# A change to a kernel

A Trainium2 kernel in raw Bass. Each change is traced through the code before it is run; then its result is given, and at the end why.

## The inputs

The reference program's inputs, by name, type and shape:

~~~text
L0_attn_x: float32 [4, 1024, 256]
L0_attn_Wq: float32 [256, 256]
L0_attn_Wk: float32 [256, 256]
L0_attn_Wv: float32 [256, 256]
L0_attn_Wf1: float32 [256, 32]
L0_attn_Wf2: float32 [32, 256]
L0_attn_Wbeta: float32 [256, 8]
L0_attn_Wog1: float32 [256, 32]
L0_attn_Wog2: float32 [32, 256]
L0_attn_norm_w: float32 [256]
L0_attn_Wo: float32 [256, 256]
L0_ffn_w1: float32 [8, 1024, 256]
L0_ffn_w2: float32 [8, 256, 512]
L0_ffn_router_w: float32 [8, 256]
~~~

## The kernel

This version passes the check below. Parts that the changes do not touch are left out, as marked.

~~~python
import numpy as np
from contextlib import ExitStack
import concourse.bass as bass
from concourse import mybir
F32 = mybir.dt.float32
I32 = mybir.dt.int32
U32 = mybir.dt.uint32
ALU = mybir.AluOpType
ACT = mybir.ActivationFunctionType
AX = mybir.AxisListType
P = 128
BATCH, SEQ, DIM = 4, 1024, 256
TOKENS = BATCH * SEQ
KCH = DIM // P
EXPERTS, INNER, TOPK = 8, 512, 2
# ... lines 16 to 18 left out
SLOTS = TOKENS * TOPK // P + EXPERTS - 1
# ... lines 20 to 23 left out
XS_SPARE = EXPERTS * ROOM
XS_ROWS = XS_SPARE + SPARE_TILES * P
XW = DIM + 4
YS_ROWS = TOPK * TOKENS + (EXPERTS + SPARE_TILES) * P
GROUPS = 4
GT = TOKENS // P // GROUPS
HEADS, HD = 8, 32
HQ = P // HD
CHAINS = (HEADS // HQ) * BATCH
RANK = 32
EPS = 1e-6
CT = 16
SUB = 2 * CT
UN = 16
PT = CT * UN
PASSES = SEQ // PT
GS = CT + 1
LEVELS = (8, 4, 2, 1)
LW, RW = 16, 24
COARSE = 2
# ... lines 44 to 47 left out
FE = sum(f[3] * f[4] * f[5] for f in FINE)
# ... lines 49 to 52 left out
HS = 33 * SUB
# ... lines 54 to 61 left out
        def _(sp):
            for x in runs[0::3]:
                sp.sem_clear(x)
        @block.scalar
        def _(act):
            for x in runs[1::3]:
                act.sem_clear(x)
        @block.vector
        def _(dve):
            for x in runs[2::3]:
                dve.sem_clear(x)
def ffn_constants():
# ... lines 74 to 78 left out
    row = np.concatenate([
# ... lines 80 to 91 left out
        self.lower, self.ones, self.row, self.part, self.next = (lasting[n] for n in ("lower", "ones", "row", "part", "next"))
        self.rows = [sb(f"rows{i}", [P, GT, XW]) for i in range(buffers)]
        self.slot_u = [sb(f"slot_u{i}", [P, TOPK, GT], U32) for i in range(buffers)]
        self.stats, self.xt = sb("stats", [P, GT, 6]), [sb(f"xt{i}", [P, KCH, P]) for i in range(2)]
# ... lines 96 to 192 left out
        before = r.p_c[0][:, 0:GT * EXPERTS].rearrange("p (i e) -> p i e", e=EXPERTS)
# ... lines 194 to 250 left out
        pool.indirect_dma_start(xs, bass.IndirectOffsetOnAxis(ap=self.slot_u[b][:, c, i:i + 1], axis=0),
                                self.rows[b][:, i, :], None).then_inc(s_scat, 16)
class Table:
# ... lines 254 to 264 left out
    def vector(self, dve, r, tb):
# ... lines 266 to 268 left out
        done, tile_f = tb("done", [P, SLOTS, EXPERTS]), tb("tile_f", [P, SLOTS])
# ... lines 270 to 287 left out
    def tails(self, sp, empty, xs, s):
        sp.wait_ge(self.s_zero, 2)
        sp.wait_ge(self.s_tail, 1)
        for e in range(EXPERTS):
            row = sp.value_load(self.tail[0:1, e:e + 1], min_val=0, max_val=XS_SPARE - P)
# ... lines 293 to 296 left out
def ffn_first(nc, tag, x_in, a, xs, ys, pool_sems):
    with ExitStack() as ctx:
        sems = []
        def sb(name, shape, dt=F32, at=ctx):
            return at.enter_context(nc.sbuf_tensor(f"{tag}_{name}", shape, dt))
        def sem(name):
            sems.append(ctx.enter_context(nc.semaphore(f"{tag}_{name}")))
            return sems[-1]
        psum = [ctx.enter_context(nc.psum_tensor(f"{tag}_bank{i}", [P, 512], F32)) for i in range(8)]
# ... lines 306 to 319 left out
                def _(sp):
                    for g in range(GROUPS):
                        for b in range(BATCH):
                            sp.dma_start(x[g][:, 2 * b:2 * b + 2, :], x_in[b * SEQ + g * PT:b * SEQ + (g + 1) * PT, :].rearrange("(i p) d -> p i d", p=P)).then_inc(s_x[g], 16)
                        if g == 0:
                            sp.dma_start(ident[:, :], a["ident"]).then_inc(s_cst, 16)
                            sp.dma_start(rw[:, :, :], a["rwt"]).then_inc(s_cst, 16)
                            Routing.load(sp, lasting, a, s_cst)
                    sp.wait_ge(table.s_zero, 2)
                    spare_rows(sp, empty, xs, s_init)
                    wts.load(sp, a, range(EXPERTS))
                    table.tails(sp, empty, xs, s_init)
                    sp.wait_ge(s_init, 16 * (SPARE_TILES + EXPERTS))
                @block.vector
                def _(dve):
                    dve.wait_ge(s_cst, 16 * 6)
                    r.link(dve, Routing.start(dve, lasting))
                    for g in range(GROUPS + 1):
                        if g < GROUPS:
                            dve.wait_ge(s_x[g], 16 * BATCH)
                            for i in range(GT):
                                r.stats_vector(dve, x[g], i)
                            r.moments_vector(dve, g)
                        if g > 0:
                            r.logits_vector(dve, g - 1)
                        if g < GROUPS:
                            r.norm_vector(dve, g, x[g])
                        if g > 0:
                            r.choose_vector(dve, g - 1)
                    table.vector(dve, r, rb)
                @block.scalar
                def _(act):
                    for g in range(GROUPS + 1):
                        if g < GROUPS:
                            r.std_scalar(act, g)
                        if g > 0:
                            r.choose_scalar(act, g - 1)
                        if g < GROUPS:
                            r.turn_scalar(act, g)
                @block.tensor
                def _(pe):
                    pe.wait_ge(s_cst, 16 * 6)
                    for g in range(GROUPS + 1):
                        if g > 0:
                            r.count_tensor(pe, g - 1)
                        if g < GROUPS:
                            r.gate_tensor(pe, g)
                @block.gpsimd
                def _(pool):
                    pool.wait_ge(s_cst, 16 * 6)
                    table.empty(pool, empty, r.part[:, 0:1])
                    for g in range(GROUPS):
                        pool.wait_ge(r.s_rows, g + 1)
                        for i in range(GT):
                            for c in range(TOPK):
                                r.scatter(pool, g, i, c, xs, pool_sems["scat"])
                    pool.wait_ge(pool_sems["scat"], 16 * TOPK * GT * GROUPS)
        experts(nc, ctx, sb, sem, psum, a, ident, table, wts, EXPERTS, xs, ys, pool_sems)
        clear(nc, sems)
def ffn_second(nc, tag, a, table, x_in, x_out, xs, ys, pool_sems):
    with ExitStack() as ctx:
        sems = []
        def sb(name, shape, dt=F32, at=ctx):
            return at.enter_context(nc.sbuf_tensor(f"{tag}_{name}", shape, dt))
        def sem(name):
            sems.append(ctx.enter_context(nc.semaphore(f"{tag}_{name}")))
            return sems[-1]
        psum = [ctx.enter_context(nc.psum_tensor(f"{tag}_bank{i}", [P, 512], F32)) for i in range(8)]
# ... lines 388 to 403 left out
def experts(nc, ctx, sb, sem, psum, a, ident, table, wts, loaded, xs, ys, pool_sems, residual=None):
    rows = [sb(f"tile{i}", [P, XW]) for i in range(2)]
# ... lines 406 to 410 left out
    first, weight, place_f = ([sb(f"{n}{i}", [P, 1]) for i in range(2)] for n in ("first", "weight", "place_f"))
    s_out = [pool_sems["out0"], pool_sems["out1"]]
# ... lines 413 to 423 left out
    with nc.Block() as block:
        @block.sync
        def _(sp):
# ... lines 427 to 442 left out
            if residual is not None:
                src, dst, s_dst = residual
                for g in range(GROUPS):
                    sp.dma_start(dst[:, g * GT:(g + 1) * GT, :], token_rows(src, g * GT * P, GT)).then_inc(s_dst, 16)
# ... lines 447 to 451 left out
        def _(pe):
# ... lines 453 to 459 left out
            def up(m, b, e, half):
# ... lines 461 to 470 left out
                t.then_inc(s_g if half == 0 else s_u, 1)
# ... lines 472 to 487 left out
            def step(j, b, last=False):
                m = 2 * j + b
                lead = isinstance(m, int) and m == 0
                if not last:
                    turn_rows(m + 1, j + (b == 1), 1 - b)
                e = expert(m)
                up(m, b, e, 0)
                if not lead:
                    turn_act(m - 1, 1 - b)
                up(m, b, e, 1)
                if not lead:
                    down(m - 1, 1 - b, expert(m - 1))
# ... lines 500 to 510 left out
        def _(act):
            def step(m, b):
                act.wait_ge(s_xT, m + 1)
                if not early(m):
                    act.wait_ge(s_u, m - 1)
                act.copy(rowsT[b][:, :], p_x[b]).then_inc(s_xTs, 1)
                act.wait_ge(s_g, m + 1)
                if not early(m):
                    act.wait_ge(s_aT, m - 1)
                act.activation(gate[b][:, :], p_g[b][:, :], ACT.Silu).then_inc(s_silu, 1)
            for b in range(2):
                step(b, b)
            with act.Fori(1, PAIRS) as j:
                for b in range(2):
                    step(2 * j + b, b)
            step(SLOTS - 1, 0)
        @block.vector
        def _(dve):
            def meta(m, j, b):
# ... lines 530 to 532 left out
                dve.tensor_tensor(first[b][:, :], rows[b][:, DIM + 3:DIM + 4], table.tab_f[:, bass.ds(m, 1)], ALU.is_equal).then_inc(s_first, 1)
# ... lines 534 to 546 left out
            def step(m, j, b, last=False):
                dve.wait_ge(s_silu, m + 1)
                dve.wait_ge(s_u, m + 1)
                dve.tensor_tensor(gate[b][:, :], gate[b][:, :], p_u[b][:, :], ALU.mult).then_inc(s_act, 1)
                if not (isinstance(m, int) and m == 0):
                    weigh(m - 1, j if b == 1 else j - 1, 1 - b)
                if not last:
                    meta(m + 1, j + (b == 1), 1 - b)
                dve.wait_ge(s_aT, m + 1)
                if not early(m):
                    dve.wait_ge(s_y, m - 1)
                dve.tensor_copy(actT[b][:, :], p_t[b][:, :]).then_inc(s_aTs, 1)
# ... lines 559 to 569 left out
        def _(pool):
            def step(m, b):
                pool.wait_ge(s_ys, m + 1)
                pool.sem_inc(s_go, 1)
                pool.indirect_dma_start(ys, bass.IndirectOffsetOnAxis(ap=place[b][:, 0:1], axis=0), yout[b][:, :], None).then_inc(s_out[b], 16)
            for b in range(2):
                step(b, b)
            with pool.Fori(1, PAIRS) as j:
                for b in range(2):
                    step(2 * j + b, b)
            step(SLOTS - 1, 0)
            for b in range(2):
                pool.wait_ge(s_out[b], 16 * (PAIRS + 1 - b))
def combine(nc, sb, sem, x, s_x, x_out, ys):
    y0, y1 = ([sb(f"{n}{g}", [P, GT, DIM]) for g in range(GROUPS)] for n in ("y0", "y1"))
    s_y, s_half, s_sum, s_st = [sem(f"ys{g}") for g in range(GROUPS)], sem("half"), sem("sum"), sem("st")
    with nc.Block() as block:
        @block.sync
        def _(sp):
            for g in range(GROUPS):
                for dst, first in ((y0, 0), (y1, TOKENS)):
                    sp.dma_start(dst[g][:, :, :], token_rows(ys, first + g * GT * P, GT)).then_inc(s_y[g], 16)
            for g in range(GROUPS):
                sp.wait_ge(s_sum, g + 1)
                sp.dma_start(token_rows(x_out, g * GT * P, GT), x[:, g * GT:(g + 1) * GT, :]).then_inc(s_st, 16)
            sp.wait_ge(s_st, 16 * GROUPS)
        @block.vector
        def _(dve):
            dve.wait_ge(s_x, 16 * GROUPS)
            for g in range(GROUPS):
                mine = x[:, g * GT:(g + 1) * GT, :]
                dve.wait_ge(s_y[g], 32)
                dve.tensor_tensor(mine, mine, y0[g][:, :, :], ALU.add).then_inc(s_half, 1)
                dve.wait_ge(s_half, g + 1)
                dve.tensor_tensor(mine, mine, y1[g][:, :, :], ALU.add).then_inc(s_sum, 1)
# ... lines 605 to 616 left out
def attn(nc, x_in, x1, x2, xs, ys, w, t_scr, f_scr, table, pool_sems):
    cst = w
    with ExitStack() as ctx:
        def last(name, shape, dt=F32):
            return ctx.enter_context(nc.sbuf_tensor(f"at_{name}", shape, dt))
        kept = []
        psum = [ctx.enter_context(nc.psum_tensor(f"at_bank{i}", [P, 512], F32)) for i in range(8)]
# ... lines 624 to 631 left out
        k, q, kb, v, gt = (last(n, [P, CHAINS, PT]) for n in ("k", "q", "kb", "v", "gt"))
        eg, ek = last("eg", [P, CHAINS, UN * GS]), last("ek", [P, CHAINS, UN * GS])
        lf = ek
        S = last("S", [P, CHAINS, HD])
        ta = last("ta", [P, UN, CHAINS, SUB + CT])
        for n in ("w", "init", "half", "x1", "stat", "st", "in0", "in1"):
            kept.append(ctx.enter_context(nc.semaphore(f"at_{n}")))
        s_w, s_init, s_half, s_x1, s_stat, s_st, *s_x = kept
        begin = ctx.enter_context(ExitStack())
        first_rows = {n: begin.enter_context(nc.sbuf_tensor(f"begin_{n}", [P, BATCH * PT // P, DIM], F32)) for n in ("xa", "ya", "yb")}
        first_rows["stats"] = begin.enter_context(nc.sbuf_tensor("begin_stats", [P, BATCH * PT // P, 6], F32))
        with nc.Block() as block:
            @block.sync
            def _(sp):
                for b in range(BATCH):
                    for n, src, row in (("xa", x_in, 0), ("ya", ys, 0), ("yb", ys, TOKENS)):
                        sp.dma_start(first_rows[n][:, 2 * b:2 * b + 2, :], token_rows(src, row + b * SEQ, PT // P)).then_inc(s_x[b // 2], 16)
                for dst, src in ((wq, "wq"), (wk, "wk"), (wv, "wv"), (wo, "wo"), (wcat, "wcat"), (rw, "rwt")):
                    sp.dma_start(dst[:, :, :], w[src]).then_inc(s_w, 16)
# ... lines 651 to 654 left out
                for dst, src in ((ident, "ident"), (headsum, "headsum"), (headcol, "headcol")):
                    sp.dma_start(dst[:, :], cst[src]).then_inc(s_w, 16)
                Routing.load(sp, lasting, cst, s_w)
                for b in range(BATCH):
                    sp.wait_ge(s_x1, b // 2 + 1)
                    sp.dma_start(token_rows(x1, b * SEQ, PT // P), first_rows["xa"][:, 2 * b:2 * b + 2, :]).then_inc(s_st, 16)
                sp.wait_ge(s_st, 16 * BATCH)
            @block.vector
            def _(dve):
# ... lines 664 to 669 left out
                xa, ya, yb, stats = (first_rows[n] for n in ("xa", "ya", "yb", "stats"))
                for h in range(2):
                    t = slice(h * BATCH * PT // P // 2, (h + 1) * BATCH * PT // P // 2)
                    dve.wait_ge(s_x[h], 16 * 3 * BATCH // 2)
                    dve.tensor_tensor(xa[:, t, :], xa[:, t, :], ya[:, t, :], ALU.add).then_inc(s_half, 1)
                    dve.wait_ge(s_half, h + 1)
                    dve.tensor_tensor(xa[:, t, :], xa[:, t, :], yb[:, t, :], ALU.add).then_inc(s_x1, 1)
                    dve.wait_ge(s_x1, h + 1)
                    for i in range(t.start, t.stop):
                        dve.bn_stats(stats[:, i, :], xa[:, i, :]).then_inc(s_stat, 1)
# ... lines 680 to 685 left out
        env = locals()
        def emission(tag):
            scope, sems = ExitStack(), []
            def sb(name, shape, dt=F32, at=scope):
                return at.enter_context(nc.sbuf_tensor(f"{tag}_{name}", shape, dt))
            def sem(name):
                sems.append(scope.enter_context(nc.semaphore(f"{tag}_{name}")))
                return sems[-1]
# ... lines 694 to 712 stand in the diff
        scope, sb, sem, sems = emission("begin")
        with scope:
            between(nc, sb, sem, psum, None, 0, env, {"o": None, "xr": None, **first_rows}, routing)
            clear(nc, sems)
        begin.close()
        with nc.Fori(0, PASSES - 1) as s:
            one("pass", s, s + 1)
        one("end", PASSES - 1, None)
        clear(nc, kept)
# ... lines 722 to 728 stand in the diff
    NKQV = 12
    EARLY = 2
    QUARTERS = [(g, c) for g in range(2) for c in range(2)]
    def both(t, g, c):
        return t[:, g * BATCH + 2 * c:g * BATCH + 2 * c + 2, :].rearrange("p c t -> p (c t)")
    def rows(t, n, b, first=0):
        return t[bass.ds(first + b * SEQ + n * PT, PT), :].rearrange("(i p) d -> p i d", p=P)
    with ExitStack() as scope:
        def tb(name, shape, dt=F32):
            return sb(name, shape, dt, at=scope)
        mean, var, rstd, dm = (tb(n, [P, NT]) for n in ("mean", "var", "rstd", "dm"))
        xT = tb("xT", [P, KCH, BATCH * PT])
        fg = tb("fg", [FG, BATCH * PT])
        th, sqy, ry, rn = ([tb(f"{n}{i}", [P, 512]) for i in range(2)] for n in ("th", "sqy", "ry", "rn"))
        sqk, lg = ([tb(f"{n}{i}", [P, 512]) for i in range(4)] for n in ("sqk", "lg"))
        xn = ya
        s_st = sem("st")
# ... lines 746 to 750 left out
        s_sq, s_ss, s_n1, s_n2, s_kn, s_bb, s_kb = (sem(n) for n in ("sq", "ss", "n1", "n2", "kn", "bb", "kb"))
        r = None
        if ends:
            r = routing(lambda n, sh, dt=F32: sb("r_" + n, sh, dt, at=scope), sem, [psum[i] for i in (0, 1, 2, 2, 3, 0)])
            if not begins:
                empty = tb("empty", [P, EXPERTS + SPARE_TILES, XW])
        with nc.Block() as block:
            @block.sync
            def _(sp):
                stores = 0
                if ends:
                    for b in range(BATCH):
                        sp.wait_ge(s_out, 2 * b + 2)
                        sp.dma_start(rows(x2, prev, b), xr[:, 2 * b:2 * b + 2, :]).then_inc(s_st, 16)
                        stores += 16
                if not begins:
                    table.tails(sp, empty, xs, s_st)
                    stores += 16 * EXPERTS
                if stores:
                    sp.wait_ge(s_st, stores)
            @block.gpsimd
            def _(pool):
                if ends:
                    for j, (g, c) in enumerate(QUARTERS):
                        pool.wait_ge(s_y, j + 1)
                        if j >= 2:
                            pool.wait_ge(s_ssy, j - 1)
                        pool.tensor_tensor(sqy[j % 2][:, :], both(o, g, c), both(o, g, c), ALU.mult).then_inc(s_sqy, 1)
                if begins:
                    for j, (g, c) in enumerate(QUARTERS):
                        pool.wait_ge(s_ev, j + 1)
                        pool.tensor_tensor(sqk[j][:, :], both(k, g, c), both(k, g, c), ALU.mult).then_inc(s_sq, 1)
                if ends:
                    if not begins:
                        table.empty(pool, empty, r.part[:, 0:1])
                    pool.wait_ge(r.s_rows, 1)
                    for i in range(GT):
                        for c in range(TOPK):
                            r.scatter(pool, 0, i, c, xs, pool_sems["scat"])
                    pool.wait_ge(pool_sems["scat"], (prev + 1) * (16 * TOPK * GT))
            @block.tensor
            def _(pe):
# ... lines 793 to 817 left out
                if begins:
                    pe.wait_ge(s_xt, NT)
# ... lines 820 to 830 left out
                if ends:
                    pe.wait_ge(s_yn, 4)
                    for i in range(NT):
                        b, half = i // 2, i % 2
# ... lines 835 to 862 left out
            def _(act):
# ... lines 864 to 874 left out
                def turn(i):
                    act.wait_ge(s_tr, i + 1)
                    act.copy(xT[:, :, i * P:(i + 1) * P], psum[i % 2][:, 0:DIM].rearrange("p (k t) -> p k t", k=KCH)).then_inc(s_xt, 1)
# ... lines 878 to 935 left out
            def _(dve):
# ... lines 937 to 980 left out
                if ends:
                    for i in range(NT + 1):
                        if i < NT:
                            dve.wait_ge(s_wo, i + 1)
                            dve.tensor_tensor(xr[:, i, :], xr[:, i, :], psum[2 + i % 2][:, 0:DIM], ALU.add).then_inc(s_out, 1)
# ... lines 986 to 991 left out
                    r.norm_vector(dve, 0, xr)
# ... lines 993 to 995 left out
                if begins:
                    for j in range(EARLY):
                        silu(j)
                if ends:
                    r.logits_vector(dve, 0)
                    r.choose_vector(dve, 0, (lambda: [silu(j) for j in range(EARLY, EARLY + 4)]) if begins else None)
                if begins:
# ... lines 1003 to 1006 left out
                    for j, (g, c) in enumerate(QUARTERS):
                        dve.wait_ge(s_n2, j + 1)
                        dve.tensor_tensor(both(k, g, c), both(k, g, c), rn[j % 2][:, :], ALU.mult).then_inc(s_kn, 1)
                        dve.wait_ge(s_kn, j + 1)
                        dve.wait_ge(s_bb, j + 1)
# ... lines 1012 to 1018 stand in the diff
    with ExitStack() as outer:
        a_sb = sb("a_sb", [P, NG, COARSE * RW], at=outer)
        fine = sb("fine", [P, HQ * FE], at=outer)
        s_tk, s_tst = sem("tk"), [sem(f"tst{i}") for i in range(2)]
        tsum = [sb(f"tsum{i}", [3 * HD, PT], at=outer) for i in range(2)]
        fsum = [sb(f"fsum{i}", [P, 2, PIECE], at=outer) for i in range(2)]
        STORES = 3 + HQ
        tk = sb("tk", [P, 3 * HQ, CT], at=outer)
        def regroup(sp, c):
            sp.wait_ge(s_tst[c % 2], 16 * STORES * (c // 2 + 1))
            for _, _, first, nb, nx, ny in FINE:
                size = nb * nx * ny
                sp.dma_start(fine[c * UN:(c + 1) * UN, HQ * first:HQ * (first + size)].rearrange("u (h x) -> u h x", h=HQ),
                             f_scr[c, :, UN * first:UN * (first + size)].rearrange("h (u x) -> u h x", u=UN)).then_inc(s_tk, 16)
            sp.dma_start(tk[c * UN:(c + 1) * UN, :, :], t_scr[c].rearrange("k (u t) -> u k t", t=CT)).then_inc(s_tk, 16)
        with ExitStack() as scope:
            def tb(name, shape):
                return sb(name, shape, at=scope)
            E = [tb(f"E{i}", [P, E_OFF[-1]]) for i in range(2)]
            gx = [tb(f"gx{i}", [P, UN * GS]) for i in range(2)]
            fd = [tb(f"fd{i}", [P, PT]) for i in range(2)]
# ... lines 1040 to 1055 left out
            def e_out(b, l, side):
                T = LEVELS[l]
                v = E[b][:, E_OFF[l]:E_OFF[l + 1]].rearrange("p (u m z e) -> p u m z e", m=8 // T, z=2, e=T + 1)
                return v[:, :, :, side, :]
            def e_keys(b, l, side):
                T = LEVELS[l]
                nb = 8 // T
                row = 2 * (T + 1)
                return bass.AP(tensor=E[b], offset=E_OFF[l] + side * (T + 1),
                               ap=[[E_OFF[-1], P], [nb * row, UN], [row, nb], [1, T], [1, 2]])
            def products(eng, b, of_q):
                for l, q, first, nb, nx, ny in FINE:
                    if q == of_q:
                        n, src = UN * nb, (f_keys, f_query)[q][b]
# ... lines 1070 to 1076 left out
            with nc.Block() as block:
                @block.vector
                def _(dve):
                    def decay(c, b, first):
# ... lines 1081 to 1094 left out
                        dve.tensor_tensor(one(ek, c).rearrange("p a (u s) -> p (a u) s", s=GS),
                                          g17[:, :, CT:GS].to_broadcast([P, UN, GS]), g17, ALU.subtract).then_inc(s_sub, 1)
# ... lines 1097 to 1155 left out
                def _(act):
                    def exps(c, b, first):
# ... lines 1158 to 1164 left out
                        act.activation(one(ek, c), one(ek, c), ACT.Exp).then_inc(s_exp, 1)
                    def evac(c, b, stored):
                        for half in range(2):
                            act.wait_ge(s_A, 2 * c + half + 1)
                            act.copy(a_sb[:, bass.ds(c * UN + half * UN // 2, UN // 2), :].rearrange("p u c -> p (u c)"),
                                     psum[2 * b + half][:, 0:UN // 2 * COARSE * RW]).then_inc(s_Ae[2 * b + half], 1)
# ... lines 1171 to 1189 left out
                def _(pe):
                    def step(j, b, first):
# ... lines 1192 to 1194 left out
                        for half in range(2):
                            if not first:
                                pe.wait_ge(s_Ae[2 * b + half], j)
                            pe.sem_inc(s_go, 1)
# ... lines 1199 to 1211 left out
                        for kind in range(3):
                            pe.matmul(psum[4 + b][kind * HD:kind * HD + HD, 0:PT], headcol[:, :], prod[b][:, kind, :], start=True, stop=True)
# ... lines 1214 to 1219 left out
                    with pe.Fori(1, CHAINS // 2) as j:
# ... lines 1221 to 1223 left out
                def _(sp):
                    for c in range(CHAINS):
                        if c > 0:
                            regroup(sp, c - 1)
                        sp.wait_ge(s_tse, c + 1)
                        for kind in range(3):
                            sp.dma_start(t_scr[c, HQ * kind:HQ * kind + HQ, :], tsum[c % 2][kind * HD:kind * HD + HQ, :]).then_inc(s_tst[c % 2], 16)
# ... lines 1231 to 1238 stand in the diff
    ng, tm = tb("ng", [P, HQ * HS]), tb("tm", [P, HQ * HS])
    aq = tb("aq", [P, CT, HQ, SUB])
    zz, pr = tb("zz", [P, HQ * CT * CT]), tb("pr", [P, 3, HQ * CT * CT])
    s_zero, s_one, s_tp, s_ev, s_fine = sem("zero"), sem("one"), sem("tp"), sem("gev"), sem("fine")
    s_diag, s_aq, s_tc, s_bk, s_bke = sem("diag"), sem("aq"), sem("tc"), sem("bk"), sem("bke")
    s_inv = sem("inv")
    KEYS, GROUPS = 4 * COARSE, 6 * COARSE
# ... lines 1246 to 1251 left out
    tc = a_sb[:, :, :].rearrange("p g c -> p (g c)")[:, 0:SUB * HQ * SUB].rearrange("p (j h i) -> p j h i", j=SUB, h=HQ)
    def place(n):
        return (COARSE - 1 - n // 4, n % 4) if n < KEYS else (COARSE - 1 - (n - KEYS) // 2, 4 + n % 2)
    def runs(n):
        level, gq = place(n)
        T = LEVELS[level]
# ... lines 1258 to 1269 left out
        _, _, first, nb, nx, ny = f
        return bass.AP(tensor=fine, offset=HQ * first + h * nb * nx * ny, ap=[[HQ * FE, P], [nx * ny, nh * nb], [1, ny], [ny, nx]])
    def inverse(eng):
        n = [0]
        def step(ins):
            n[0] += 1
            ins.then_inc(s_inv, 1)
            if n[0] > 1:
                eng.wait_ge(s_inv, n[0] - 1)
        for size, m in enumerate(SIZES):
# ... lines 1280 to 1301 left out
            def zmult(x):
                kk = m - 1 - x
                dst = z if x == 0 else pv[x % 3]
                return eng.tensor_tensor(dst[:, :, :, 0:kk + 1], blk(ng, m, m, kk, kk + 1, di=0), blk(tm, kk, m, 0, kk + 1, dj=0), ALU.mult)
# ... lines 1306 to 1308 left out
            def xmult(kk):
                rows = m - kk
                out = blk(tm, m, m, 0, m) if kk == 0 else pv[kk % 3][:, :, 0:rows, :]
                return eng.tensor_tensor(out, blk(tm, m + kk, rows, m + kk, m, di=0), z[:, :, kk:kk + 1, :].to_broadcast([P, blocks, rows, m]), ALU.mult)
            def xadd(kk):
                rows = m - kk
                out = blk(tm, m + kk, rows, 0, m)
                return eng.tensor_tensor(out, out, pv[kk % 3][:, :, 0:rows, :], ALU.add)
            product(zmult, zadd)
            product(xmult, xadd)
        assert n[0] == STEPS
    with nc.Block() as block:
# ... lines 1321 to 1326 stand in the diff
                if n >= 8:
                    pe.wait_ge(s_ev, n - 7)
                for cc in range(4):
                    col = place(n)[0] * RW + 4 * place(n)[1] + cc
                    t = pe.transpose(psum[n % 8][:, cc * P:(cc + 1) * P], a_sb[:, :, col], ident[:, :])
                t.then_inc(s_tp, 1)
            for n in range(12):
# ... lines 1334 to 1344 left out
                for cc in range(4):
                    src = aq[:, 4 * n + cc, :, :] if n < 4 else tc[:, 4 * (n - 4) + cc, :, :]
                    t = pe.transpose(psum[n % 8][:, cc * P:(cc + 1) * P], src.rearrange("p h i -> p (h i)"), ident[:, :])
                t.then_inc(s_bk, 1)
        @block.scalar
        def _(act):
            def zeros(shape):
                return bass.AP(tensor=mask, offset=0, ap=[[UN * GS, P]] + [[0, n] for n in shape])
            def rest():
                for m in (1,) + SIZES:
                    blocks = HQ * SUB // (2 * m)
                    dst = bass.AP(tensor=tm, offset=m, ap=[[HQ * HS, P], [2 * m * (SUB + 1), blocks], [SUB, m], [1, m]])
                    act.copy(dst, zeros((blocks, m, m))).then_inc(s_zero, 1)
                act.copy(aq[:, :, :, :], zeros((CT, HQ, SUB))).then_inc(s_zero, 1)
                act.wait_ge(s_zero, len(SIZES) + 2)
                act.wait_ge(s_tk, 16 * (1 + len(FINE)) * CHAINS)
                for x in range(2):
                    dst = bass.AP(tensor=aq, offset=x, ap=[[HQ * CT * SUB, P], [SUB, HQ], [HQ * SUB + 2, CT]])
                    act.copy(dst, tk[:, (1 + x) * HQ:(2 + x) * HQ, :]).then_inc(s_aq, 1)
                for f in FINE:
                    T = LEVELS[f[0]]
                    if f[1] == 1:
                        for h in range(HQ):
                            dst = bass.AP(tensor=aq, offset=T * HQ * SUB + h * SUB, ap=[[HQ * CT * SUB, P], [2 * T * HQ * SUB + 4 * T, f[3]], [HQ * SUB, f[5]], [1, f[4]]])
                            act.copy(dst, entries(f, h, 1)).then_inc(s_aq, 1)
            for n in range(GROUPS):
# ... lines 1371 to 1374 left out
                for cc, cnt, isq, row0, i0, l0, width in runs(n):
                    src = bank[:, :, cc:cc + cnt, place(n)[0], l0:l0 + width]
                    dst = (aq[:, :, :, :].rearrange("p t h i -> p h t i") if isq else ngv)[:, :, row0:row0 + cnt, i0:i0 + width]
                    i = act.copy(dst, src)
                i.then_inc(s_ev, 1)
            def compact(rows, cols):
                act.copy(tc[:, rows, :, cols], tmv[:, :, rows, cols].rearrange("p h j i -> p j h i")).then_inc(s_tc, 1)
            for n in range(12):
# ... lines 1383 to 1394 left out
                act.copy(ta[:, :, :, col:col + 4].rearrange("p u c j -> p c u j"),
                         psum[n % 8][:, :].rearrange("p (j c u) -> p c u j", j=4, c=CHAINS)).then_inc(s_bke, 1)
        @block.vector
        def _(dve):
            dve.memset(tm[:, :].rearrange("p (h j s) -> p h j s", h=HQ, s=SUB + 1)[:, :, :, 0:1], 1.0).then_inc(s_one, 1)
            dve.wait_ge(s_tk, 16 * (1 + len(FINE)) * CHAINS)
            dst = bass.AP(tensor=tm, offset=SUB, ap=[[HQ * HS, P], [HS, HQ], [2 * (SUB + 1), CT]])
            dve.tensor_copy(dst, tk[:, 0:HQ, :]).then_inc(s_diag, 1)
            for f in reversed(FINE):
                T = LEVELS[f[0]]
                if f[1] == 0:
                    dst = bass.AP(tensor=ng, offset=2 * T * SUB, ap=[[HQ * HS, P], [4 * T * (SUB + 1), HQ * f[3]], [SUB, f[5]], [1, f[4]]])
                    dve.tensor_copy(dst, entries(f, 0, HQ)).then_inc(s_fine, 1)
            dve.wait_ge(s_one, 1)
# ... lines 1409 to 1416 stand in the diff
    RO = KQ + SUB
    with ExitStack() as scope:
        def tb(name, shape):
            return sb(name, shape, at=scope)
        kq = [tb(f"kq{i}", [P, CHAINS, KQ]) for i in range(2)]
        kd = [tb(f"kd{i}", [P, CHAINS, SUB]) for i in range(2)]
        tu = [tb(f"tu{i}", [P, CHAINS, SUB]) for i in range(2)]
        ar = [tb(f"ar{i}", [P, CHAINS, KQ]) for i in range(2)]
        vi = [tb(f"vi{i}", [P, CHAINS, CT, 2]) for i in range(2)]
        Rt = [tb(f"Rt{i}", [P, HC, SUB]) for i in range(2)]
        R, U, D, dS = ([tb(f"{n}{i}", [P, HC, HD]) for i in range(2)] for n in ("R", "U", "D", "dS"))
        b_p = [psum[f][:, 0:HC * RO].rearrange("p (c x) -> p c x", c=HC) for f in range(2)]
        b_u = [psum[2 + f][:, 0:HC * HD] for f in range(2)]
        s_pad, s_go = sem("pad"), sem("go")
# ... lines 1431 to 1450 stand in the diff
            def _(pool):
                for i in range(2):
                    pool.memset(vi[i][:, :, :, 0:1], 0.0).then_inc(s_pad, 1)
                def stage(u, b, first):
                    def t(x, at=0, step=CT):
                        return x[:, :, bass.ds(u * step + at, CT)]
                    if not first:
                        pool.wait_ge(s_r[1], u - 1)
                        pool.wait_ge(s_kr, u - 1)
                        pool.wait_ge(s_Rt[1], u - 1)
                    keys = kq[b][:, :, 0:SUB].rearrange("p c (t r) -> p c t r", r=2)
                    ends = kd[b][:, :, :].rearrange("p c (t r) -> p c t r", r=2)
                    for r in range(2):
                        pool.tensor_tensor(keys[:, :, :, r], t(kb), t(eg, r, GS), ALU.mult)
                    pool.tensor_tensor(kq[b][:, :, SUB:KQ], t(q), t(eg, 1, GS), ALU.mult).then_inc(s_kq, 1)
                    pool.tensor_copy(vi[b][:, :, :, 1], t(v)).then_inc(s_vi, 1)
                    for r in range(2):
                        i = pool.tensor_tensor(ends[:, :, :, r], t(k), t(ek, r, GS), ALU.mult)
# ... lines 1469 to 1483 stand in the diff
            def _(pe):
                def step(u, b, first):
                    def tiles(product):
                        for c in range(HC):
# ... lines 1488 to 1490 left out
                    for f in range(2):
# ... lines 1492 to 1497 left out
                        pe.sem_inc(s_go, 1)
                        tiles(lambda c, r: pe.matmul(b_p[f][r, c, 0:KQ], S[r, ch + c, :], kq[b][r, ch + c, :],
                                                     start=(c == 0), stop=False, skip_group_check=True)).then_inc(s_r[f], 1)
                    for f in range(2):
# ... lines 1502 to 1505 left out
                        pe.sem_inc(s_go, 1)
                        tiles(lambda c, r: pe.matmul(b_u[f][r, c * HD:(c + 1) * HD], tu[b][r, ch + c, :], R[f][r, c, :],
                                                     start=True, stop=True)).then_inc(s_u[f], 1)
                    for f in range(2):
# ... lines 1510 to 1513 left out
                        pe.sem_inc(s_go, 1)
# ... lines 1515 to 1522 left out
            def _(act):
                def stage(u, b, first):
                    if not first:
                        act.wait_ge(s_d[1], u - 1)
                    row = ta[:, bass.ds(u, 1), :, :].rearrange("p a c j -> p (a c) j")
                    act.copy(tu[b][:, :, :], row[:, :, 0:SUB])
                    act.copy(ar[b][:, :, 0:CT], row[:, :, SUB:KQ]).then_inc(s_ta, 1)
                def step(u, b, first, last):
                    for f in range(2):
                        act.wait_ge(s_u[f], u + 1)
                        if not (isinstance(u, int) and u == 0):
                            act.wait_ge(s_d[f], u)
                        act.copy(U[f][:, :, :].rearrange("p c v -> p (c v)"), b_u[f]).then_inc(s_U[f], 1)
                    for f in range(2):
                        act.wait_ge(s_dS[f], u + 1)
                        act.copy(o[:, HC * f:HC * f + HC, bass.ds(u * CT, CT)], b_p[f][:, :, SUB:KQ]).then_inc(s_O[f], 1)
                    if not last:
                        stage(u + 2, b, False)
                for b in range(2):
                    stage(b, b, True)
                for b in range(2):
                    step(b, b, True, False)
                with act.Fori(1, UN // 2 - 1) as j:
                    for b in range(2):
                        step(2 * j + b, b, False, False)
                for b in range(2):
                    step(UN - 2 + b, b, False, True)
            @block.vector
            def _(dve):
# ... lines 1552 to 1558 stand in the diff
                            dve.wait_ge(s_vi, u + 1)
                        dve.wait_ge(s_r[f], u + 1)
                        dve.tensor_tensor(Rt[f][:, :, :], vi[b][:, ch, :, :].rearrange("p c t r -> p c (t r)"),
                                          b_p[f][:, :, 0:SUB], ALU.add).then_inc(s_Rt[f], 1)
                        dve.wait_ge(s_Rt[f], u + 1)
                        dve.transpose(R[f][:, :, :], Rt[f][:, :, :]).then_inc(s_R[f], 1)
                        if not (isinstance(u, int) and u == 0):
                            dve.wait_ge(s_S[f], u)
# ... lines 1567 to 1574 stand in the diff
                        dve.transpose(dS[f][:, :, :], b_p[f][:, :, KQ:RO]).then_inc(s_dS[f], 1)
                        dve.wait_ge(s_dec[f], u + 1)
                        dve.wait_ge(s_dS[f], u + 1)
                        dve.tensor_tensor(S[:, ch, :], D[f][:, :, :], dS[f][:, :, :], ALU.add).then_inc(s_S[f], 1)
                dve.wait_ge(s_pad, 2)
# ... lines 1580 to 1593 stand in the diff
    return {n: ctx.enter_context(nc.semaphore(f"{tag}_{n}")) for n in ("scat", "out0", "out1")}
def macaron(nc, a, x, out):
    def scratch(name, shape):
        return nc.dram_tensor(name, shape, F32, kind="Internal").ap()
    with ExitStack() as ctx:
        pool_sems = [pool_dma_semaphores(nc, ctx, tag) for tag in ("pool1", "pool2")]
        x1, x2 = scratch("x1", [TOKENS, DIM]), scratch("x2", [TOKENS, DIM])
        xs, ys = scratch("xs", [XS_ROWS, XW]), scratch("ys", [YS_ROWS, DIM])
        ffn_first(nc, "ffn1", x, a, xs, ys, pool_sems[0])
        def sb(name, shape, dt=F32):
            return ctx.enter_context(nc.sbuf_tensor(f"table_{name}", shape, dt))
        table = Table(sb, lambda n: ctx.enter_context(nc.semaphore(f"table_{n}")))
        attn(nc, x, x1, x2, xs, ys, a, scratch("t", [CHAINS, 3 * HQ, PT]), scratch("f", [CHAINS, HQ, UN * FE]), table, pool_sems[1])
        ffn_second(nc, "ffn2", a, table, x2, out, xs, ys, pool_sems[1])
def layouts(i):
    def chunks(w):
        return w.reshape(KCH, P, -1).transpose(1, 0, 2)
    w = {n: i["L0_attn_" + n] for n in "Wq Wk Wv Wf1 Wf2 Wbeta Wog1 Wog2 norm_w Wo".split()}
    return {
        "x": i["L0_attn_x"].reshape(TOKENS, DIM),
# ... lines 1614 to 1617 left out
        "w2t": i["L0_ffn_w2"].transpose(0, 2, 1).reshape(EXPERTS, ICH, P, DIM).transpose(0, 2, 1, 3),
# ... lines 1619 to 1634 left out
~~~

## The check

Each version is built for the chip and then run in the instruction-level simulator with its race detector on. The run must end, and the outputs must be finite and agree with the reference within bounds. A version can fail by a data race, a semaphore race, a deadlock, NaN or inf, wrong values, a read of memory that it has not written, or a refusal by the build. The simulator fills memory that was never written with NaN and refuses most reads of bytes that still belong to an earlier tile.

## Change 1, to the kernel above

~~~diff
--- before.py
+++ after.py
@@ -694,19 +694,25 @@
             return scope, sb, sem, sems
         def routing(sb, sem, banks):
             return Routing(lasting, sb, sem, banks, rw, ident, 1)
-        def rows(sb, z, begins):
-            b = dict.fromkeys(("o", "xr", "xa", "ya", "yb", "stats"))
-            b["o"], b["xr"] = sb("o", [P, CHAINS, PT], at=z), sb("xr", [P, BATCH * PT // P, DIM], at=z)
+        def fetched(sb, sem, begins):
+            b = dict.fromkeys(("o", "xr", "xa", "ya", "stats"))
+            b["xr"] = sb("xr", [P, BATCH * PT // P, DIM])
             if begins:
-                b.update({n: sb(n, [P, BATCH * PT // P, DIM], at=z) for n in ("xa", "ya", "yb")})
+                b["xa"] = sb("xa", [P, BATCH * PT // P, DIM])
+            b.update({n: sem(n) for n in ("pre", "nxt", "nhalf", "nx1", "nst")})
+            return b
+        def rows(sb, z, b, begins):
+            b["o"] = sb("o", [P, CHAINS, PT], at=z)
+            if begins:
+                b["ya"] = sb("ya", [P, BATCH * PT // P, DIM], at=z)
                 b["stats"] = sb("stats", [P, BATCH * PT // P, 6], at=z)
-            return b
         def one(tag, s, nxt):
             scope, sb, sem, sems = emission(tag)
             with scope:
-                decays_and_triangles(nc, sb, sem, psum, s, env)
+                b = fetched(sb, sem, nxt is not None)
+                decays_and_triangles(nc, sb, sem, psum, s, env, b, nxt)
                 with ExitStack() as z:
-                    b = rows(sb, z, nxt is not None)
+                    rows(sb, z, b, nxt is not None)
                     scan(nc, sb, sem, psum, s, env, b, nxt)
                     between(nc, sb, sem, psum, s, nxt, env, b, routing)
                 clear(nc, sems)
@@ -722,7 +728,7 @@
 def between(nc, sb, sem, psum, prev, nxt, env, z, routing):
     (x2, xs, wq, wk, wv, wo, wcat, wrank, ident, headsum, epsk, eps4, k, q, kb, v, gt, lf, table, pool_sems) = (
         env[n] for n in ("x2 xs wq wk wv wo wcat wrank ident headsum epsk eps4 k q kb v gt lf table pool_sems").split())
-    o, xr, xa, ya, yb, stats = (z[n] for n in ("o", "xr", "xa", "ya", "yb", "stats"))
+    o, xr, xa, ya, stats = (z[n] for n in ("o", "xr", "xa", "ya", "stats"))
     ends, begins = prev is not None, nxt is not None
     NT = BATCH * PT // P
     JOBS = [(wh, g, c) for wh in range(4) for g in range(2) for c in range(2)]
@@ -1012,7 +1018,7 @@
                         dve.tensor_tensor(both(kb, g, c), both(k, g, c), psum[4 + j][:, :], ALU.mult).then_inc(s_kb, 1)
                 if ends and not begins:
                     table.vector(dve, r, tb)
-def decays_and_triangles(nc, sb, sem, psum, s, env):
+def decays_and_triangles(nc, sb, sem, psum, s, env, z, nxt):
     (k, q, kb, lf, eg, ek, ta, mask, ident, headcol, t_scr, f_scr) = (
         env[n] for n in "k q kb lf eg ek ta mask ident headcol t_scr f_scr".split())
     NG = CHAINS * UN
@@ -1231,8 +1237,10 @@
                         for h in range(HQ):
                             src = bass.AP(tensor=fsum[c % 2], offset=h * 2 * PIECE, ap=[[HD * 2 * PIECE, 4], [PIECE, 2], [1, PIECE]])
                             sp.dma_start(f_scr[c, h, :].rearrange("(e q x) -> q e x", e=2, q=4), src).then_inc(s_tst[c % 2], 16)
-        invert(nc, outer, sb, sem, psum, env, a_sb, tk, fine, s_tk, regroup)
-def invert(nc, scope, sb, sem, psum, env, a_sb, tk, fine, s_tk, regroup):
+        invert(nc, outer, sb, sem, psum, s, env, a_sb, tk, fine, s_tk, regroup, z, nxt)
+def pass_rows(t, n, b, first=0):
+    return t[bass.ds(first + b * SEQ + n * PT, PT), :].rearrange("(i p) d -> p i d", p=P)
+def invert(nc, scope, sb, sem, psum, s, env, a_sb, tk, fine, s_tk, regroup, z, nxt):
     ident, ta, mask = (env[n] for n in ("ident", "ta", "mask"))
     def tb(name, shape):
         return sb(name, shape, at=scope)
@@ -1321,6 +1329,24 @@
         @block.sync
         def _(sp):
             regroup(sp, CHAINS - 1)
+            if nxt is not None:
+                for b in range(BATCH):
+                    sp.dma_start(z["xa"][:, 2 * b:2 * b + 2, :], pass_rows(env["x_in"], nxt, b)).then_inc(z["nxt"], 16)
+            for b in range(BATCH):
+                sp.dma_start(z["xr"][:, 2 * b:2 * b + 2, :], pass_rows(env["x1"], s, b)).then_inc(z["pre"], 16)
+            if nxt is not None:
+                sp.wait_ge(z["nx1"], 16 * BATCH)
+                for b in range(BATCH):
+                    sp.dma_start(pass_rows(env["x1"], nxt, b), z["xa"][:, 2 * b:2 * b + 2, :]).then_inc(z["nst"], 16)
+        if nxt is not None:
+            @block.gpsimd
+            def _(pool):
+                pool.wait_ge(z["nxt"], 16 * BATCH)
+                for b in range(BATCH):
+                    pool.dma_start(z["xa"][:, 2 * b:2 * b + 2, :], pass_rows(env["ys"], nxt, b), accum_op=ALU.add).then_inc(z["nhalf"], 16)
+                pool.wait_ge(z["nhalf"], 16 * BATCH)
+                for b in range(BATCH):
+                    pool.dma_start(z["xa"][:, 2 * b:2 * b + 2, :], pass_rows(env["ys"], nxt, b, TOKENS), accum_op=ALU.add).then_inc(z["nx1"], 16)
         @block.tensor
         def _(pe):
             for n in range(GROUPS):
@@ -1409,8 +1435,8 @@
             dve.wait_ge(s_diag, 1)
             inverse(dve)
 def scan(nc, sb, sem, psum, s, env, z, nxt):
-    k, q, kb, v, eg, ek, ta, S, x_in, x1, ys = (env[n] for n in "k q kb v eg ek ta S x_in x1 ys".split())
-    o, xr, xa, ya, yb, stats = (z[n] for n in ("o", "xr", "xa", "ya", "yb", "stats"))
+    k, q, kb, v, eg, ek, ta, S = (env[n] for n in "k q kb v eg ek ta S".split())
+    o, xa, stats, s_pre, s_x1, s_st = (z[n] for n in ("o", "xa", "stats", "pre", "nx1", "nst"))
     NT = BATCH * PT // P
     HC = CHAINS // 2
     KQ = SUB + CT
@@ -1431,20 +1457,12 @@
         s_kq, s_kd, s_kr, s_ta, s_vi = sem("kq"), sem("kd"), sem("kr"), sem("ta"), sem("vi")
         s_r, s_u, s_d, s_Rt, s_R, s_dec, s_dS, s_S, s_U, s_O = ([sem(f"{n}{f}") for f in range(2)] for n in
             ("r", "u", "d", "Rts", "Rs", "dec", "dSs", "Ss", "Us", "Os"))
-        s_pre, s_nxt, s_half, s_x1, s_st, s_stat = (sem(n) for n in ("pre", "nxt", "nhalf", "nx1", "nst", "nstat"))
-        def rows(t, n, b, first=0):
-            return t[bass.ds(first + b * SEQ + n * PT, PT), :].rearrange("(i p) d -> p i d", p=P)
+        s_stat = sem("nstat")
+        STAT = 4
         with nc.Block() as block:
             @block.sync
             def _(sp):
-                loads = [(xa, x_in, nxt, 0, s_nxt), (ya, ys, nxt, 0, s_nxt), (yb, ys, nxt, TOKENS, s_nxt)] if nxt is not None else []
-                for dst, src, n, first, done in loads + [(xr, x1, s, 0, s_pre)]:
-                    for b in range(BATCH):
-                        sp.dma_start(dst[:, 2 * b:2 * b + 2, :], rows(src, n, b, first)).then_inc(done, 16)
                 if nxt is not None:
-                    sp.wait_ge(s_x1, 1)
-                    for b in range(BATCH):
-                        sp.dma_start(rows(x1, nxt, b), xa[:, 2 * b:2 * b + 2, :]).then_inc(s_st, 16)
                     sp.wait_ge(s_st, 16 * BATCH)
                 sp.wait_ge(s_pre, 16 * BATCH)
             @block.gpsimd
@@ -1469,15 +1487,7 @@
                     i.then_inc(s_kd, 1)
                 for b in range(2):
                     stage(b, b, True)
-                with pool.Fori(1, UN // 4) as j:
-                    for b in range(2):
-                        stage(2 * j + b, b, False)
-                if nxt is not None:
-                    pool.wait_ge(s_nxt, 16 * 3 * BATCH)
-                    pool.tensor_tensor(xa[:, :, :], xa[:, :, :], ya[:, :, :], ALU.add).then_inc(s_half, 1)
-                    pool.wait_ge(s_half, 1)
-                    pool.tensor_tensor(xa[:, :, :], xa[:, :, :], yb[:, :, :], ALU.add).then_inc(s_x1, 1)
-                with pool.Fori(UN // 4, UN // 2) as j:
+                with pool.Fori(1, UN // 2) as j:
                     for b in range(2):
                         stage(2 * j + b, b, False)
             @block.tensor
@@ -1552,7 +1562,7 @@
                 def turn(u, b):
                     dve.wait_ge(s_kd, u + 1)
                     dve.transpose(ar[b][:, :, CT:KQ], kd[b][:, :, :]).then_inc(s_kr, 1)
-                def step(u, b, last, statistics=()):
+                def step(u, b, last, row=None):
                     for f in range(2):
                         ch = slice(HC * f, HC * f + HC)
                         if f == 0:
@@ -1567,8 +1577,9 @@
                         dve.tensor_tensor(D[f][:, :, :], S[:, ch, :], eg[:, ch, bass.ds(u * GS + CT, 1)].to_broadcast([P, HC, HD]), ALU.mult).then_inc(s_dec[f], 1)
                     if not last:
                         turn(u + 1, 1 - b)
-                    for i in statistics:
-                        dve.bn_stats(stats[:, i, :], xa[:, i, :]).then_inc(s_stat, 1)
+                    if row is not None:
+                        dve.bn_stats(stats[:, bass.ds(row, 1), :].rearrange("p a s -> p (a s)"),
+                                     xa[:, bass.ds(row, 1), :].rearrange("p a d -> p (a d)")).then_inc(s_stat, 1)
                     for f in range(2):
                         ch = slice(HC * f, HC * f + HC)
                         dve.wait_ge(s_d[f], u + 1)
@@ -1580,14 +1591,19 @@
                 turn(0, 0)
                 step(0, 0, False)
                 step(1, 1, False)
-                with dve.Fori(1, UN // 2 - 1) as j:
+                with dve.Fori(1, STAT // 2) as j:
                     for b in range(2):
                         step(2 * j + b, b, False)
-                tiles = range(NT) if nxt is not None else ()
                 if nxt is not None:
-                    dve.wait_ge(s_x1, 1)
-                step(UN - 2, 0, False, tiles[:NT // 2])
-                step(UN - 1, 1, True, tiles[NT // 2:])
+                    dve.wait_ge(s_x1, 16 * BATCH)
+                with dve.Fori(STAT // 2, (STAT + NT) // 2) as j:
+                    for b in range(2):
+                        step(2 * j + b, b, False, 2 * j + b - STAT if nxt is not None else None)
+                with dve.Fori((STAT + NT) // 2, UN // 2 - 1) as j:
+                    for b in range(2):
+                        step(2 * j + b, b, False)
+                step(UN - 2, 0, False)
+                step(UN - 1, 1, True)
                 if nxt is not None:
                     dve.wait_ge(s_stat, NT)
 def pool_dma_semaphores(nc, ctx, tag):
~~~

### Trace

1. Hunks in order.
- `rows` is split. `fetched` makes `xr`, `xa` and the semaphores `pre`, `nxt`, `nhalf`, `nx1`, `nst` at emission scope; `rows` keeps `o`, `ya`, `stats`; `yb` goes.
- `between` drops `yb` from its unpacking.
- `decays_and_triangles` and `invert` gain `z`, `nxt` (and `s` for `invert`).
- `invert`'s sync queue gains loads of `xa` and `xr` and a store to `x1`; a new gpsimd body adds two rounds of accumulating DMAs from `ys`.
- `scan` loses those loads, the store and the two Pool adds; its Pool loops merge into `Fori(1, UN // 2)`.
- The Vector steps take one `row` of statistics each instead of four in each of the last two steps.

2. Constants: PT = 256, PASSES = 4, CHAINS = 8, NT = 8, UN = 16, BATCH = 4. `one("pass", s, s + 1)` covers s = 0, 1, 2; `one("end", 3, None)` is the last. The preamble still passes `**first_rows` with `yb`; an extra key is harmless, and its `update` supplies `xa`, `ya`, `stats`, `o` and `xr`. Whether omitted lines of `between` use `yb` is not shown; `xn = ya` is the visible reuse.

3. Name check in `invert`. Does `z` collide with the `z` in `dst = z if x == 0 else pv[x % 3]`? That use indexes `z[:, :, kk:kk + 1, :]` with `blocks` and `m`, which vary inside `inverse`'s loop. Its assignment is in omitted lines, and a per-size view has to be made inside that loop, hence local to `inverse`. The sync body's `z["xa"]` then reads the parameter. `env = locals()` in `attn` holds arguments `x_in`, `x1`, `ys`, so these lookups resolve.

4. Who writes `xa` and in what order? Four HWDGE loads each add 16 to `nxt`, total 64. Pool waits `16 * BATCH` = 64, so all four have landed. Four accumulates from `ys` rows at `b * SEQ + nxt * 256` add 64 to `nhalf`; Pool waits 64. Four more, from offset TOKENS, add 64 to `nx1`. The Trainium skill's DMA page warns that an accumulate beside another access of the same bytes loses writes, and asks for a wait on the earlier DMA's semaphore. Both waits are for the full sum, and within a round the four destinations `2*b:2*b+2` are disjoint. The order holds.

5. Legality of the accumulate: that page ties accumulation during DMA to SWDGE, that is, GpSimd. Source and destination are fp32, the destination is SBUF and each element is named once. Both sides have a 128 dimension as slowest and a 256-element contiguous run. The operand form is allowed; the page states no restriction on a register-held source row.

6. The store: sync waits `nx1` at 64, then writes `x1` rows of pass nxt from `xa`, adding 64 to `nst`. Nothing writes `xa` afterwards; bn_stats only reads it. `scan`'s sync waits `s_st` at 64 before that block ends, so the next pass's `xr` load of the same `x1` rows comes after. The concurrent `xr` load reads rows of pass s, 256 rows away within each batch, so no bytes are shared. For s = 0 the `x1` rows came from the preamble, which ends `sp.wait_ge(s_st, 16 * BATCH)`.

7. Does `xr` reach `between` safely? Its four loads add 64 to `pre`; `scan`'s sync still has `sp.wait_ge(s_pre, 16 * BATCH)`. `between`'s Vector adds into `xr` in a later block. In the end pass `xr` is loaded too, while `xa` stays None and every use is under `nxt is not None`.

8. Deadlock: sync in `invert` issues `regroup` and all loads before waiting on `nx1`. Pool needs only `nxt`, which comes from already issued DMAs. Neither waits for the `invert` compute. No cycle.

9. Vector trips in `scan`: steps 0 and 1, then `Fori(1, 2)` gives u = 2, 3. After the wait on `s_x1` at 64, `Fori(2, 6)` gives u = 4 to 11 with `row = 2 * j + b - 4`: j = 2 gives 0, 1; j = 3 gives 2, 3; j = 5 gives 6, 7. Then `Fori(6, 7)` gives u = 12, 13, and finally 14 and 15. All 16 steps run once, and each of eight rows gets one bn_stats, so `s_stat` reaches 8 = NT, matching the last wait. The operands flatten to [P, 6] and [P, 256], as before.

10. Pool stages: two before the loop, then j = 1 to 7 gives u = 2 to 15. The old split `1..UN//4` and `UN//4..UN//2` gave the same trips. The removed adds take `s_half`, old `s_nxt` and old `s_x1` with them; the one remaining wait on `s_x1` in `scan` is now for 64, with eight statistics after it.

11. Clearing: `nhalf` and `nx1` lie in `sems`, which `clear(nc, sems)` zeroes each pass. The kernel's other Pool DMA semaphores, `scat`, `out0`, `out1`, are made outside those lists, and `scat` is waited cumulatively as `(prev + 1) * (16 * TOPK * GT)`. Is a clear of a SWDGE semaphore a fault? By ordering it is sound: `nhalf`'s 64 is awaited by Pool, `nx1`'s 64 by sync and Vector, both before the blocks end and before `clear`. The Trainium skill's DMA page asks for zero at first DMA use and multiples of 16, which holds; it does not say that a SWDGE semaphore may or may not be cleared. This remains open, as the strongest risk.

12. Space: during `invert`, `xr` and `xa` add 16,384 bytes per partition. Printed large items: k, q, kb, v, gt 40,960; eg, ek 17,408; ta 24,576; S 1,024; a_sb 24,576; ng and tm 33,792; aq 8,192; zz 4,096; pr 12,288; tk 768; tsum 2,048. With the two rows this is 186,112 bytes against about 212,992 usable. Weights, `fine`, `fsum`, constants and routing must fit in 26,880. wq, wk, wv, wo look like 2 KiB each; the rest is partly omitted. No overflow is shown. In `between`, the loss of `yb` saves 8 KiB.

13. Weighing. Data order, trip counts and operand forms close. The riskiest new access is the second accumulate into `xa`, closed by `pool.wait_ge(z["nhalf"], 16 * BATCH)`. What remains is the clearing of Pool-incremented semaphores, which the rest of the kernel avoids, and space in `invert`. Neither is shown to fail, so the forecast is a pass with moderate confidence.

Verdict before the run: it passes the check (chance of passing: 55 in 100).

### Result

The version failed with a semaphore race.

~~~text
SemaphoreRace: Pool (I-4181) drains, which waits for semaphore $195 pass_nhalf to reach 128, the software DGE's count for the DMAs it queued on it, but the semaphore is at 64 after being decremented or cleared without a dma_reset: on hardware Pool is still waiting (dma_reset the semaphore before clearing it).
~~~

## Trying a fix

Step 11 left this open: `clear(nc, sems)` zeroes `pass_nhalf` after pass 0, while the software DGE's count runs on to 128; pass 1 brings $195 only to 64. `nx1` has the same slip. Both need uncleared semaphores and cumulative waits, as `scat` has.

~~~diff
--- before.py
+++ after.py
@@ -700,5 +700,6 @@
             if begins:
                 b["xa"] = sb("xa", [P, BATCH * PT // P, DIM])
-            b.update({n: sem(n) for n in ("pre", "nxt", "nhalf", "nx1", "nst")})
+            b.update({n: sem(n) for n in ("pre", "nxt", "nst")})
+            b.update({n: pool_sems[n] for n in ("nhalf", "nx1")})
             return b
         def rows(sb, z, b, begins):
@@ -1336,5 +1337,5 @@
                 sp.dma_start(z["xr"][:, 2 * b:2 * b + 2, :], pass_rows(env["x1"], s, b)).then_inc(z["pre"], 16)
             if nxt is not None:
-                sp.wait_ge(z["nx1"], 16 * BATCH)
+                sp.wait_ge(z["nx1"], nxt * (16 * BATCH))
                 for b in range(BATCH):
                     sp.dma_start(pass_rows(env["x1"], nxt, b), z["xa"][:, 2 * b:2 * b + 2, :]).then_inc(z["nst"], 16)
@@ -1345,5 +1346,5 @@
                 for b in range(BATCH):
                     pool.dma_start(z["xa"][:, 2 * b:2 * b + 2, :], pass_rows(env["ys"], nxt, b), accum_op=ALU.add).then_inc(z["nhalf"], 16)
-                pool.wait_ge(z["nhalf"], 16 * BATCH)
+                pool.wait_ge(z["nhalf"], nxt * (16 * BATCH))
                 for b in range(BATCH):
                     pool.dma_start(z["xa"][:, 2 * b:2 * b + 2, :], pass_rows(env["ys"], nxt, b, TOKENS), accum_op=ALU.add).then_inc(z["nx1"], 16)
@@ -1596,5 +1597,5 @@
                         step(2 * j + b, b, False)
                 if nxt is not None:
-                    dve.wait_ge(s_x1, 16 * BATCH)
+                    dve.wait_ge(s_x1, nxt * (16 * BATCH))
                 with dve.Fori(STAT // 2, (STAT + NT) // 2) as j:
                     for b in range(2):
@@ -1614,4 +1615,5 @@
     with ExitStack() as ctx:
         pool_sems = [pool_dma_semaphores(nc, ctx, tag) for tag in ("pool1", "pool2")]
+        pool_sems[1].update({n: ctx.enter_context(nc.semaphore(f"pool2_{n}")) for n in ("nhalf", "nx1")})
         x1, x2 = scratch("x1", [TOKENS, DIM]), scratch("x2", [TOKENS, DIM])
         xs, ys = scratch("xs", [XS_ROWS, XW]), scratch("ys", [YS_ROWS, DIM])
~~~

Both semaphores now outlive the passes and are never cleared. With `nxt` 1, 2, 3 the waits ask for 64, 128 and 192, which are the totals queued. Each pass's waits end before the next pass's increments. Two semaphores leave the pass and two join `pool2`, so its count is unchanged. Register-held wait counts already serve `scat`. The main risk is a later fault that the stop in pass 1 hid. Chance of passing: 85 in 100.

The patched version passed the check.

The pass bears out cumulative waits on uncleared semaphores for both rounds; the patched version was not run on a chip. No run tried `nx1` alone. "Both need uncleared semaphores" is too strong: the message also offers `dma_reset` before the clear. The patch cures the fault and keeps the accumulating DMAs and their overlap; the semaphore count is unchanged only within a pass, since `pool2` grows by two that are held through `ffn_first` and `ffn_second` as well.

## Why change 1 failed

The deciding rule comes from the message: a semaphore raised by software-DGE DMAs needs a `dma_reset` before it is cleared if a later Pool drain waits for the software DGE's count on it, since the count of queued increments outlives the clear. Before the change Pool's `tensor_tensor` instructions raised `nhalf` and `nx1`, so no such count stood against them.

By the message a chip is harmed too, since Pool would still be waiting; no chip run shows it.

The trace in hindsight. Step 11 reached the place and left it open. It says "By ordering it is sound" and rests on the skill's rule of zero at first DMA use and multiples of 16. It assumed that a finished, awaited semaphore may be cleared whoever raised it; zero at first use does not make a later clear safe. Step 13 then set the open point aside as "Neither is shown to fail". Its "Pool-incremented semaphores, which the rest of the kernel avoids" is also too wide: `s_kq`, raised by Pool's `tensor_tensor`, is cleared in every pass, while `scat`, `out0` and `out1`, which Pool's DMAs raise, stay uncleared.

Step 4's 64 is right for the waits of each trip, but step 8 closed deadlock with "Pool needs only `nxt`", without carrying the software DGE's count into the second trip, although step 2 had listed s = 0, 1, 2. Step 2 also slips, without effect on the result, in speaking of an `update` in the preamble: that call passes the literal `{"o": None, "xr": None, **first_rows}`, in which `o` and `xr` are None.

The printed code gave the sign: `scat`, `out0` and `out1` live in `pool_dma_semaphores`, outside the cleared lists, and `scat` is awaited at `(prev + 1) * (16 * TOPK * GT)`. The patched version follows that arrangement. The space sum of step 12, 186,112 bytes, recounts correctly.

To carry over. When work moves from Pool compute or sync-issued DMAs to Pool-issued DMAs, check whether the semaphore they raise is decremented or cleared without a `dma_reset`, for example between loop trips. If it is, either `dma_reset` it before the clear, as the message offers, or keep it outside the cleared list and wait on cumulative values, as the patch does.
